# A change to a kernel

A Trainium2 kernel in raw Bass. Each change is traced through the code before it is run; then its result is given, and at the end why.

## The inputs

From the reference program:

~~~python
kernel_name = 'mk_metaformer_d4_conv_nhwc256_r2_9624d7'
~~~

The reference program's inputs, by name, type and shape:

~~~text
x: float32 [8, 32, 32, 128]
L0_conv_w1: float32 [128, 16]
L0_conv_b1: float32 [16]
L0_conv_w2: float32 [16, 128]
L0_conv_b2: float32 [128]
L0_conv_gamma: float32 [128]
L0_conv_beta: float32 [128]
L0_conv_moving_mean: float32 [128]
L0_conv_moving_var: float32 [128]
L0_ffn_gate_w: float32 [128, 8]
L0_ffn_gate_b: float32 [8]
L0_ffn_w1: float32 [8, 128, 512]
L0_ffn_b1: float32 [8, 512]
L0_ffn_w2: float32 [8, 512, 128]
L0_ffn_b2: float32 [8, 128]
L1_conv_W1: float32 [128, 32]
L1_conv_b1: float32 [32]
L1_conv_W2: float32 [32, 72]
L1_conv_b2: float32 [72]
L1_ffn_Wg: float32 [128, 8]
L1_ffn_bg: float32 [8]
L1_ffn_W1: float32 [8, 128, 512]
L1_ffn_b1: float32 [8, 512]
L1_ffn_W2: float32 [8, 512, 128]
L1_ffn_b2: float32 [8, 128]
L2_conv_base_weight: float32 [128, 128]
L2_conv_spline_weight: float32 [128, 128, 9]
L2_conv_spline_scaler: float32 [128, 128]
L2_conv_bn_base_gamma: float32 [128]
L2_conv_bn_base_beta: float32 [128]
L2_conv_bn_base_mean: float32 [128]
L2_conv_bn_base_var: float32 [128]
L2_conv_bn_spline_gamma: float32 [128]
L2_conv_bn_spline_beta: float32 [128]
L2_conv_bn_spline_mean: float32 [128]
L2_conv_bn_spline_var: float32 [128]
L2_ffn_gate_w: float32 [128, 8]
L2_ffn_gate_b: float32 [8]
L2_ffn_W1: float32 [8, 128, 256]
L2_ffn_b1: float32 [8, 256]
L2_ffn_W2: float32 [8, 256, 128]
L2_ffn_b2: float32 [8, 128]
L3_conv_W: float32 [128, 128]
L3_ffn_gate_w: float32 [128, 16]
L3_ffn_gate_b: float32 [16]
L3_ffn_w1: float32 [16, 128, 256]
L3_ffn_w2: float32 [16, 128, 256]
L3_ffn_w3: float32 [16, 256, 128]
~~~

## The kernel

This version passes the check below. Parts that the changes do not touch are left out, as marked.

~~~python
from contextlib import ExitStack
import numpy as np
import concourse.bass as bass
from concourse import mybir
ALU = mybir.AluOpType
ACT = mybir.ActivationFunctionType
AX = mybir.AxisListType
F32 = mybir.dt.float32
BF16 = mybir.dt.bfloat16
I32 = mybir.dt.int32
P = 128
C = 128
B, HH, WW = 8, 32, 32
IMG = HH * WW
N = B * IMG
NT = N // P
TPB = IMG // P
BANK = 512
ROW = C + 2
REGION = N + P
# ... lines 21 to 32 left out
        self.base = 0
class Chain:
    def __init__(self, eng, sem, before):
        self.eng, self.sem, self.before, self.n = eng, sem, before, 0
    def note(self, ins):
        self.n += 1
        ins.then_inc(self.sem.h, 1)
    def settle(self):
        self.eng.wait_ge(self.sem.h, self.before + self.n)
    def link(self, ins):
        self.note(ins)
        self.settle()
# ... lines 45 to 66 left out
class Core:
    def __init__(self, nc, ctx, ins, out):
        self.nc, self.ctx, self.ins, self.out = nc, ctx, ins, out
        self.sems = {}
        def sb(name, shape, dt=F32):
            return ctx.enter_context(nc.sbuf_tensor(name, shape, dt))
        self.sb = sb
        self.x = sb("residual", [P, NT, C])
        self.ch = sb("channel_major", [P, B * 34 * 34])
        self.rows0 = sb("rows_first_choice", [P, NT, ROW])
        self.rows1 = sb("rows_second_choice", [P, NT, ROW])
        self.wts = sb("expert_weights", [P, 12288])
        self.ps = ctx.enter_context(nc.psum_tensor("psum", [P, 8, BANK], F32))
        self.xn = self.flat(self.rows0)[:, 0:N].rearrange("p (t c) -> p t c", c=C)
        self.mixed = self.flat(self.rows1)[:, 0:N]
# ... lines 82 to 102 left out
        self.returned = nc.dram_tensor("returned", (N * 2, C), F32, kind="Internal").ap()
    @staticmethod
    def flat(t):
        return t[:].rearrange("p t c -> p (t c)")
    def sem(self, name):
        if name not in self.sems:
            self.sems[name] = Sem(self.ctx.enter_context(self.nc.semaphore(name)))
        return self.sems[name]
    def advance(self, **counts):
        for name, n in counts.items():
            self.sems[name].base += n
def constants(k):
    nc = k.nc
    s_set = k.sem("const_set")
    s_made = k.sem("const_made")
    s_x = k.sem("x_loaded")
    x_dram = k.ins["x"].rearrange("b h w c -> (b h w) c").rearrange("(t p) c -> p t c", p=P)
    with ExitStack() as ctx, nc.Block() as block:
        int_rank = ctx.enter_context(nc.sbuf_tensor("int_rank", [P, EMAX], I32))
        int_region = ctx.enter_context(nc.sbuf_tensor("int_region", [P, EMAX], I32))
        int_part = ctx.enter_context(nc.sbuf_tensor("int_part", [P, 1], I32))
        int_tile = ctx.enter_context(nc.sbuf_tensor("int_tile", [P, 144], I32))
        @block.sync
        def _(sp):
            for b in range(B):
                sp.dma_start(k.x[:, b * TPB:(b + 1) * TPB, :], x_dram[:, b * TPB:(b + 1) * TPB, :]).then_inc(s_x.h, 16)
            sp.wait_ge(s_x.h, 16 * B)
            sp.wait_ge(s_made.h, 4)
            sp.dma_start(k.dispatched[EMAX * REGION:EMAX * REGION + P, :], k.pad_rows[:]).then_inc(s_x.h, 16)
            sp.dma_start(k.dispatched[8 * REGION:8 * REGION + P, :], k.pad_rows[:]).then_inc(s_x.h, 16)
            sp.wait_ge(s_x.h, 16 * (B + 2))
        @block.vector
        def _(dve):
            dve.memset(k.ident[:], 0.0).then_inc(s_set.h, 1)
            dve.memset(k.tri[:], 1.0).then_inc(s_set.h, 1)
            dve.memset(k.ones[:], 1.0).then_inc(s_set.h, 1)
            dve.memset(k.pad_rows[:], 0.0).then_inc(s_set.h, 1)
            dve.memset(k.zeros[:], 0.0).then_inc(s_set.h, 1)
            for j, value in enumerate((1e-3, 1e-5, 1e-6, 1e-7)):
                dve.memset(k.eps[:, j:j + 1], value)
            dve.wait_ge(s_made.h, 8)
            dve.tensor_copy(k.rank[:], int_rank[:])
            dve.tensor_copy(k.region[:], int_region[:])
            dve.tensor_copy(k.partition[:], int_part[:])
            dve.tensor_copy(k.tile_no[:], int_tile[:])
        @block.gpsimd
        def _(pool):
            pool.wait_ge(s_set.h, 4)
            pool.affine_select(out=k.ident[:], in_=k.ident[:], compare_op=ALU.not_equal, fill=1.0, base=0,
                               pattern=[[-1, P]], channel_multiplier=1).then_inc(s_made.h, 1)
            pool.affine_select(out=k.tri[:], in_=k.tri[:], compare_op=ALU.is_ge, fill=0.0, base=0,
                               pattern=[[1, P]], channel_multiplier=-1).then_inc(s_made.h, 1)
            pool.iota(k.pad_rows[:].bitcast(I32)[:, C:C + 1], pattern=[[0, 1]], base=NOWHERE,
                      channel_multiplier=0).then_inc(s_made.h, 1)
            pool.iota(int_rank[:], pattern=[[-1, EMAX]], base=EMAX, channel_multiplier=0).then_inc(s_made.h, 1)
            pool.iota(int_region[:], pattern=[[REGION, EMAX]], base=-1, channel_multiplier=0).then_inc(s_made.h, 1)
            pool.iota(int_part[:], pattern=[[0, 1]], base=0, channel_multiplier=1).then_inc(s_made.h, 1)
            pool.iota(int_tile[:], pattern=[[1, 144]], base=0, channel_multiplier=0).then_inc(s_made.h, 1)
            pool.iota(k.token_id[:], pattern=[[2 * P, NT], [1, 2]], base=0, channel_multiplier=2).then_inc(s_made.h, 1)
            pool.iota(k.token_id1[:], pattern=[[P, NT]], base=0, channel_multiplier=1)
    k.advance(const_set=5, const_made=8, x_loaded=16 * (B + 2))
STAT_OPS = 6
def finish_stats(dve, k, ch, tiles=slice(0, NT)):
    mean, var4, spare = k.mean[:, tiles], k.var4[:, tiles], k.rstd[:, tiles]
    def col(j):
        return k.stats[:, tiles, j]
    ch.note(dve.tensor_tensor(mean, col(1), col(4), ALU.add))
    ch.note(dve.tensor_tensor(var4, col(1), col(4), ALU.subtract))
    ch.note(dve.tensor_tensor(spare, col(2), col(5), ALU.add))
    ch.settle()
    ch.note(dve.tensor_scalar(mean, mean, 0.5, None, ALU.mult))
    ch.link(dve.tensor_tensor(var4, var4, var4, ALU.mult))
    ch.link(dve.scalar_tensor_tensor(out=var4, in0=spare, scalar=4.0 / C, in1=var4, op0=ALU.mult, op1=ALU.add))
def norm_mixer(k, layer, spline=None, involution=None):
    nc = k.nc
    choices = FFN[layer - 1]["K"] if layer else 0
    names = ("choices_added", "norm_step", "root_ready", "rstd_ready", "norm_most", "norm_rest",
             "turned", "turned_copied", "border_cleared")
    s = {n: k.sem(n) for n in names}
    s_back = [k.sem(f"rows_back{b}") for b in range(B)]
    padded = layer <= 1
    per = min(choices, 1) + TPB
    ch4 = k.ch[:].rearrange("p (b h w) -> p b h w", b=B, h=34)
    by_scalar = (1, 2, 4, 5, 7) if spline else (3, 7)
    def when(name, n):
        return s[name].h, s[name].base + n
    with ExitStack() as ctx, nc.Block() as block:
        if choices:
            size = TPB * choices * C
            rooms = [k.wts[:, j * size:(j + 1) * size] for j in range(B - 2)]
            rooms += [k.flat(k.rows1)[:, j * size:(j + 1) * size] for j in range(2)]
            back = [r.rearrange("p (t c) -> p t c", t=TPB) for r in rooms]
            src = k.returned[0:N * choices, :].rearrange("(t p k) c -> p t (k c)", p=P, k=choices)
            @block.sync
            def _(sp):
                for b in range(B):
                    sp.dma_start(back[b], src[:, b * TPB:(b + 1) * TPB, :]).then_inc(s_back[b].h, 16)
        if involution:
            @block.gpsimd
            def _(pool):
                involution.make_gather(pool)
        if choices == 2:
            @block.gpsimd
# ... lines 206 to 213 stand in the diff
                dve.memset(k.ch[:], 0.0).then_inc(s["border_cleared"].h, 1)
            if spline:
                spline.prepare(dve)
            if involution:
                involution.prepare(dve)
            for b in range(B):
# ... lines 220 to 226 stand in the diff
                    ch.link(dve.tensor_tensor(k.x[:, tiles, :], k.x[:, tiles, :], back[b][:, :, 0:C], ALU.add))
                for t in range(b * TPB, (b + 1) * TPB):
                    ch.note(dve.bn_stats(k.stats[:, t, :], k.x[:, t, :]))
            if involution:
                involution.take_bias(dve)
            ch = Chain(dve, s["norm_step"], s["norm_step"].base + B * per)
            ch.settle()
            finish_stats(dve, k, ch)
            dve.wait_ge(*when("root_ready", 1))
            dve.reciprocal(k.rstd[:], k.rstd[:]).then_inc(s["rstd_ready"].h, 1)
            dve.wait_ge(*when("rstd_ready", 1))
            dve.scalar_tensor_tensor(out=k.var4[:], in0=k.mean[:], scalar=-1.0, in1=k.rstd[:], op0=ALU.mult,
                                     op1=ALU.mult).then_inc(s["rstd_ready"].h, 1)
            def image_range(b):
                dve.wait_ge(*when("turned_copied", b + 1))
                spline.image_range(dve, b)
            for b in range(B):
# ... lines 244 to 246 left out
                ins.then_inc(s["norm_most"].h, 1)
# ... lines 248 to 252 left out
        @block.tensor
        def _(pe):
            if spline:
                spline.turn(pe)
            if involution:
                involution.turn(pe)
            for b in range(B):
                pe.wait_ge(*when("norm_most", b + 1))
                pe.wait_ge(*when("norm_rest", b + 1))
                if b >= 2:
                    pe.wait_ge(*when("turned_copied", b - 1))
                for t in range(TPB):
                    bank, at = 2 * (b % 2) + t // 4, (t % 4) * P
                    ins = pe.transpose(k.ps[:, bank, at:at + P], k.xn[:, b * TPB + t, :], k.ident[:])
                ins.then_inc(s["turned"].h, 1)
        @block.scalar
        def _(act):
            if spline:
                spline.roots(act)
            act.wait_ge(*when("norm_step", B * per + STAT_OPS))
            act.activation(k.rstd[:], k.var4[:], ACT.Sqrt, bias=k.eps6, scale=0.25).then_inc(s["root_ready"].h, 1)
            act.wait_ge(*when("rstd_ready", 2))
            if layer == 0:
                act.wait_ge(*when("border_cleared", 1))
            def normalise(b):
                for t in (b * TPB + j for j in by_scalar):
                    ins = act.activation(k.xn[:, t, :], k.x[:, t, :], ACT.Identity, scale=k.rstd[:, t:t + 1],
                                         bias=k.var4[:, t:t + 1])
                ins.then_inc(s["norm_rest"].h, 1)
            def keep(b):
                act.wait_ge(*when("turned", b + 1))
                turned = k.ps[:, 2 * (b % 2):2 * (b % 2) + 2, :]
                if padded:
                    ins = act.activation(ch4[:, b, 1:33, 1:33], turned.rearrange("p a (h w) -> p (a h) w", w=WW), ACT.Copy)
                else:
                    ins = act.activation(k.ch[:, b * IMG:(b + 1) * IMG], turned.rearrange("p a n -> p (a n)"), ACT.Copy)
                ins.then_inc(s["turned_copied"].h, 1)
            normalise(0)
            for b in range(B):
                if b + 1 < B:
                    normalise(b + 1)
                keep(b)
    k.advance(norm_step=B * per + STAT_OPS, root_ready=1, rstd_ready=2, norm_most=B, norm_rest=B, turned=B,
              turned_copied=B)
# ... lines 297 to 303 stand in the diff
    i = k.ins
    if layer == 0:
        return i["L0_ffn_gate_w"], i["L0_ffn_gate_b"], i["L0_ffn_w1"], i["L0_ffn_b1"], i["L0_ffn_w2"], i["L0_ffn_b2"]
    if layer == 1:
        return i["L1_ffn_Wg"], i["L1_ffn_bg"], i["L1_ffn_W1"], i["L1_ffn_b1"], i["L1_ffn_W2"], i["L1_ffn_b2"]
    if layer == 2:
        return i["L2_ffn_gate_w"], i["L2_ffn_gate_b"], i["L2_ffn_W1"], i["L2_ffn_b1"], i["L2_ffn_W2"], i["L2_ffn_b2"]
    return i["L3_ffn_gate_w"], i["L3_ffn_gate_b"], i["L3_ffn_w1"], i["L3_ffn_w2"], i["L3_ffn_w3"], None
ROUTE_STATS = 1 + TPB + STAT_OPS
FIRST_IMAGES = [6, 6, 4, 6]
FIRST_TILES = [8 * 6 - 8, 16 * 6 - 16, 16 * 4 - 8, 16 * 6 - 16]
class Router:
    BANK_A, BANK_B = 6, 7
    def __init__(self, k, layer, ctx, mixed, mixed_ready, room=None, scalar_norm=False, halves=None, folded=None):
# ... lines 318 to 323 left out
        self.T = N * K // P + E
# ... lines 325 to 332 left out
        self.s = {n: k.sem(n) for n in names}
        taken = 0
        def sb(name, shape, dt=F32):
            nonlocal taken
            size = int(np.prod(shape[1:]))
            if room is None or dt == BF16 or taken + size > room.shape[1]:
                return ctx.enter_context(nc.sbuf_tensor(f"{name}_{layer}", shape, dt))[:]
            view = room[:, taken:taken + size]
            taken += size
# ... lines 342 to 366 left out
        self.ntf = sb("tiles", [P, E])
# ... lines 368 to 378 left out
        self.rows = [k.rows0, k.rows1]
    def when(self, name, n):
        return self.s[name].h, self.s[name].base + n
# ... lines 382 to 395 left out
    def load_weights(self, sp):
        for dst, src in expert_weight_loads(self.k, self.layer):
            sp.dma_start(dst, src).then_inc(self.s["weights_loaded"].h, 16)
# ... lines 399 to 407 left out
    def turn_back(self, pe, b):
# ... lines 409 to 413 left out
        sem, n = self.mixed_ready(b)
        pe.wait_ge(sem.h, n)
# ... lines 416 to 422 left out
    def turn_rows(self, pe, b):
        pe.wait_ge(*self.when("rows_ready", b + 1))
        for t in range(TPB):
            bank, at = (self.BANK_A, self.BANK_B)[t // 4], (t % 4) * P
            ins = pe.transpose(self.k.ps[:, bank, at:at + P], self.k.rows0[:, b * TPB + t, 0:C], self.k.ident[:])
# ... lines 428 to 449 left out
        ch = Chain(dve, self.s["route_reset"], self.s["route_reset"].base)
# ... lines 451 to 465 left out
    def add_half(self, dve, b, h):
        k = self.k
        ch = Chain(dve, self.s["add_step"], self.s["add_step"].base + b * self.stat_ops + h * (1 + TPB // 2))
        dve.wait_ge(*self.mixed_ready(b, h))
        tiles = slice(b * TPB + h * TPB // 2, b * TPB + (h + 1) * TPB // 2)
        xs = k.x[:, tiles, :].rearrange("p t c -> p (t c)")
        ch.link(dve.tensor_tensor(xs, xs, self.halves(h), ALU.add))
        for t in range(tiles.start, tiles.stop):
            ch.note(dve.bn_stats(k.stats[:, t, :], k.x[:, t, :]))
        return ch
    def add(self, dve, b):
        if self.halves:
            ch = self.add_half(dve, b, 1)
            ch.settle()
            finish_stats(dve, self.k, ch, slice(b * TPB, (b + 1) * TPB))
            return
        k, tiles = self.k, slice(b * TPB, (b + 1) * TPB)
        ch = Chain(dve, self.s["add_step"], self.s["add_step"].base + b * self.stat_ops)
        if self.folded:
            dve.wait_ge(*self.when("sum_kept", b + 1))
        else:
            dve.wait_ge(*self.when("mix_turned", b + 1))
            xs = k.x[:, tiles, :].rearrange("p t c -> p (t c)")
            both = k.ps[:, self.BANK_A:self.BANK_B + 1, :].rearrange("p a n -> p (a n)")
            ch.link(dve.tensor_tensor(xs, xs, both, ALU.add))
# ... lines 491 to 493 left out
        finish_stats(dve, k, ch, tiles)
        assert ch.n == self.stat_ops
    def norm(self, dve, b):
        k, tiles = self.k, slice(b * TPB, (b + 1) * TPB)
        dve.wait_ge(*self.when("route_root", b + 1))
        dve.reciprocal(k.rstd[:, tiles], k.rstd[:, tiles]).then_inc(self.s["route_rstd"].h, 1)
        dve.wait_ge(*self.when("route_rstd", b + 1))
        for t in range(b * TPB, (b + 1) * TPB):
            ins = dve.tensor_scalar(k.rows0[:, t, 0:C], k.x[:, t, :], k.mean[:, t:t + 1], k.rstd[:, t:t + 1],
# ... lines 503 to 505 left out
    def invert(self, dve, b):
        k, tiles = self.k, slice(b * TPB, (b + 1) * TPB)
        dve.wait_ge(*self.when("route_root", b + 1))
        dve.reciprocal(k.rstd[:, tiles], k.rstd[:, tiles]).then_inc(self.s["route_rstd"].h, 1)
        dve.wait_ge(*self.when("route_rstd", 2 * b + 1))
        dve.scalar_tensor_tensor(out=k.var4[:, tiles], in0=k.mean[:, tiles], scalar=-1.0, in1=k.rstd[:, tiles],
                                 op0=ALU.mult, op1=ALU.mult).then_inc(self.s["route_rstd"].h, 1)
        self.address(dve, b)
    def address(self, dve, b):
        k, tiles = self.k, slice(b * TPB, (b + 1) * TPB)
        for c in range(self.K):
            src = k.token_id1[:, tiles] if self.K == 1 else k.token_id[:, tiles, c]
            dve.tensor_copy(self.rows[c][:].bitcast(I32)[:, tiles, C], src)
# ... lines 519 to 521 left out
        ch = Chain(dve, self.s["choose_step"], self.s["choose_step"].base + b * self.choose_ops)
# ... lines 523 to 545 left out
    def place(self, dve, b):
        k, E, K, f = self.k, self.E, self.K, self.f
        oh, pos, tmp, exo, wsum = self.oh, self.pos, self.tmp, self.exo, self.wsum
        tiles = slice(b * TPB, (b + 1) * TPB)
        ch = Chain(dve, self.s["place_step"], self.s["place_step"].base + b * self.place_ops)
# ... lines 551 to 573 left out
        dve.tensor_copy(k.rows0[:, tiles, C + 1], w0).then_inc(self.s["slots_ready"].h, 1)
        if K == 2:
            dve.tensor_tensor(k.rows1[:, tiles, C + 1], w0, exo[:, :, E], ALU.mult).then_inc(self.s["slots_ready"].h, 1)
# ... lines 577 to 583 left out
        ch.note(dve.scalar_tensor_tensor(out=self.seg_tmp[:, 0, 0:n], in0=here, scalar=mine, in1=self.seg_step[:, 0:n],
                                         op0=ALU.is_le, op1=ALU.mult, accum_out=tile))
        ch.link(dve.scalar_tensor_tensor(out=self.seg_tmp[:, 1, 0:n], in0=here, scalar=mine, in1=jumps,
                                         op0=ALU.is_le, op1=ALU.mult, accum_out=row))
# ... lines 588 to 593 left out
        ch = Chain(dve, self.s["plan_step"], self.s["plan_step"].base)
# ... lines 595 to 605 left out
        ch = Chain(dve, self.s["plan_step"], self.s["plan_step"].base + self.plan_ops)
# ... lines 607 to 615 left out
        ch.link(dve.scalar_tensor_tensor(out=start[:, E:n], in0=whole, scalar=float(P), in1=start[:, 0:E], op0=ALU.mult,
                                         op1=ALU.add))
        ch.note(dve.tensor_tensor_scan(self.seg_end[:], self.seg_ones[:], self.seg_len[:], 0.0, ALU.mult, ALU.add))
        ch.link(dve.tensor_tensor(jump[:], start[:, 1:n + 1], start[:, 0:n], ALU.subtract))
        ch.link(dve.scalar_tensor_tensor(out=jump[:], in0=self.seg_len[:], scalar=float(-P), in1=jump[:], op0=ALU.mult,
                                         op1=ALU.add))
# ... lines 622 to 626 left out
    def keep_sum(self, act, b):
        k, tiles = self.k, slice(b * TPB, (b + 1) * TPB)
        act.wait_ge(*self.when("mix_turned", b + 1))
        bank = self.fold_bank(b)
        act.activation(k.x[:, tiles, :].rearrange("p t c -> p (t c)"),
                       k.ps[:, bank:bank + 2, :].rearrange("p a n -> p (a n)"), ACT.Copy).then_inc(self.s["sum_kept"].h, 1)
    def root(self, act, b):
        k, tiles = self.k, slice(b * TPB, (b + 1) * TPB)
        act.wait_ge(*self.when("add_step", (b + 1) * self.stat_ops))
        act.activation(k.rstd[:, tiles], k.var4[:, tiles], ACT.Sqrt, bias=k.eps5,
                       scale=0.25).then_inc(self.s["route_root"].h, 1)
    def normalise(self, act, b):
        k = self.k
        act.wait_ge(*self.when("route_rstd", 2 * b + 2))
        for t in range(b * TPB, (b + 1) * TPB):
            ins = act.activation(k.rows0[:, t, 0:C], k.x[:, t, :], ACT.Identity, scale=k.rstd[:, t:t + 1],
                                 bias=k.var4[:, t:t + 1])
        ins.then_inc(self.s["rows_ready"].h, 1)
    def keep_rows(self, act, b):
        k, tiles = self.k, slice(b * TPB, (b + 1) * TPB)
# ... lines 647 to 651 left out
        if self.K == 2:
            act.activation(k.rows1[:, tiles, 0:C], k.rows0[:, tiles, 0:C], ACT.Copy).then_inc(self.s["rows_copied"].h, 1)
# ... lines 654 to 665 left out
    def slots_known(self, pool, b):
        K = self.K
# ... lines 668 to 691 left out
    def done(self):
        E, K = self.E, self.K
        self.k.advance(mix_turned=0 if self.halves else B, sum_kept=B if self.folded else 0, add_step=B * self.stat_ops, route_root=B,
# ... lines 695 to 699 left out
def expert_weight_loads(k, layer):
    f = FFN[layer]
    E, F = f["E"], f["F"]
    _, _, w1, b1, w2, b2 = ffn_inputs(k, layer)
# ... lines 704 to 711 left out
def expert_weight_views(k, layer):
# ... lines 713 to 715 left out
    first = k.wts[:, 0:E * wide].rearrange("p (e f) -> p e f", e=E)
    second = k.wts[:, E * wide:E * wide + E * F].rearrange("p (e j c) -> p e j c", e=E, j=F // P)
# ... lines 718 to 725 left out
class Experts:
    PSX, PSH, PSY = 0, 2, 4
    HB = 4
    def __init__(self, k, layer, ctx, route, load_next=None):
# ... lines 730 to 733 left out
        self.T = N * K // P + E
# ... lines 735 to 743 left out
        self.s = {n: k.sem(n) for n in names}
        self.s_row = [k.sem(f"slot_rows{r}") for r in range(RING)]
        self.s_out = [k.sem(f"results_sent{r}") for r in range(RING)]
# ... lines 747 to 749 left out
        def room(rows, a, n):
# ... lines 751 to 753 left out
            return k.flat((k.rows0, k.rows1)[rows])[:, at:at + a * n].rearrange("p (a n) -> p a n", n=n)
# ... lines 755 to 757 left out
        if f["guard"]:
            self.gm = room(0, 6, C)
            self.carry = ctx.enter_context(nc.sbuf_tensor("guard_carry", [P, 2], F32))
        if self.b2 is not None:
            self.b2rows, self.wb = room(0, E, C), room(0, 4, C)
            self.bcol = ctx.enter_context(nc.sbuf_tensor(f"bias_columns_{layer}", [P, E * J], F32))
    def when(self, name, n):
        return self.s[name].h, self.s[name].base + n
# ... lines 766 to 769 left out
    def weights_here(self, eng):
        sem = self.k.sem("weights_loaded")
        eng.wait_ge(sem.h, sem.base + self.loads)
    def tiles(self, eng, step):
# ... lines 774 to 790 left out
    def sync(self, sp):
        k, route = self.k, self.route
        def load(t, u):
            row = sp.value_load(k.tile_row[0:1, bass.ds(t, 1)], min_val=0, max_val=self.E * REGION)
            if past(t, RING):
                sp.wait_ge(self.s_out[u].h, self.s_out[u].base + (t - u) * (16 // RING))
# ... lines 797 to 829 left out
    def tensor(self, pe):
# ... lines 831 to 852 left out
        back, rows, gate, rank = self.tail["pe"]
# ... lines 854 to 874 left out
        self.tiles(pe, step)
        result(self.T - 2, (self.T - 2) % RING)
        result(self.T - 1, (self.T - 1) % RING)
    def scalar(self, act):
# ... lines 879 to 885 left out
        def activate(t, u):
# ... lines 887 to 897 left out
            for j in range(self.J):
                cols = slice(j * P, (j + 1) * P)
# ... lines 900 to 928 left out
        self.tiles(act, step)
    def vector(self, dve):
# ... lines 931 to 947 left out
        def scale(t, u):
            dve.wait_ge(*self.when("y_ready", t + 1))
            if past(t, RING):
                dve.wait_ge(self.s_out[u].h, self.s_out[u].base + (t - u) * (16 // RING))
# ... lines 952 to 973 left out
        add, norm, choose, place, plan = self.tail["dve"]
# ... lines 975 to 1002 left out
        self.tiles(dve, step)
# ... lines 1004 to 1007 left out
    def gpsimd(self, pool):
        k, route, T = self.k, self.route, self.T
        last = pool.to_reg(N * self.K - 1)
        start = self.tail["send"]
        for t in range(T):
# ... lines 1013 to 1019 left out
            pool.indirect_dma_start(
                out=k.returned[0:N * self.K, :],
                out_offset=bass.IndirectOffsetOnAxis(ap=self.rt[:, u, C:C + 1].bitcast(I32), axis=0),
                in_=self.ys[:, u, :], in_offset=None, bounds_check=last, oob_is_err=False).then_inc(self.s_out[u].h, 16)
        for u in range(RING):
            pool.wait_ge(self.s_out[u].h, self.s_out[u].base + 16 * self.uses[u])
    def done(self):
        k, T = self.k, self.T
        k.advance(x_turned=T, x_copied=T, w_copied=0 if self.vector_copies else T, hidden_ready=T, act_ready=T,
                  y_ready=T, y_read=T, weights_loaded=self.loads)
        if self.gated:
            k.advance(gated_ready=T)
        if self.guard:
            k.advance(guard_step=3 * T, y_guarded=T)
        if self.b2 is not None:
            k.advance(bias_columns=16, bias_rows=16, bias_weighted=T)
        for r in range(RING):
            self.s_row[r].base += 16 * self.uses[r]
            self.s_out[r].base += 16 * self.uses[r]
def load_columns(sp, sem, dst, vectors):
    for j, v in enumerate(vectors):
        sp.dma_start(dst[:, j:j + 1], v.rearrange("(c a) -> c a", a=1)).then_inc(sem.h, 16)
def mixer_fractal(k, load_next):
    nc, i = k.nc, k.ins
    RED = i["L0_conv_w1"].shape[1]
    names = ("mix_loaded", "mix_v", "mix_range", "mix_allmax", "mix_logs", "mix_contrast", "mix_squares", "mix_energy",
             "mix_sq1", "mix_bn", "mix_prep", "mix_zeroed", "mix_mm", "mix_excite", "mix_sig", "mix_root", "mix_excited", "mix_sim", "mix_used", "mix_minus")
    s = {n: k.sem(n) for n in names}
    def when(name, n):
        return s[name].h, s[name].base + n
# ... lines 1050 to 1053 left out
    slope = k.flat(k.rows0).rearrange("p (b n) -> p b n", b=B)[:, :, 0:IMG]
    energy = k.mixed.rearrange("p (b n) -> p b n", b=B)
    with ExitStack() as ctx, nc.Block() as block:
        def sb(name, shape, dt=F32):
            return ctx.enter_context(nc.sbuf_tensor(name, shape, dt))
# ... lines 1059 to 1112 left out
        def _(sp):
            load_columns(sp, s["mix_loaded"], vec, [i["L0_conv_b2"], i["L0_conv_gamma"], i["L0_conv_beta"],
                                                    i["L0_conv_moving_mean"], i["L0_conv_moving_var"]])
            sp.dma_start(w1[:], i["L0_conv_w1"]).then_inc(s["mix_loaded"].h, 16)
            sp.dma_start(w2[:], i["L0_conv_w2"]).then_inc(s["mix_loaded"].h, 16)
            sp.dma_start(b1[:], i["L0_conv_b1"].rearrange("(c a) -> c a", a=1)).then_inc(s["mix_loaded"].h, 16)
            sp.wait_ge(*when("mix_loaded", 16 * 8))
            sp.wait_ge(*when("mix_logs", 4 * B))
            ex.sync_early(sp)
            route.load_gate(sp)
            route.load_weights(sp)
            ex.sync(sp)
# ... lines 1125 to 1129 left out
        def _(dve):
# ... lines 1131 to 1226 left out
        @block.gpsimd
        def _(pool):
            pool.wait_ge(*when("mix_range", 1))
            pool.partition_all_reduce(rngall[:].rearrange("p a b -> p (a b)"), rng[:].rearrange("p a b -> p (a b)"), P,
                                      bass.bass_isa.ReduceOp.max).then_inc(s["mix_allmax"].h, 1)
            route.send_most(pool)
            ex.gpsimd(pool)
        @block.scalar
        def _(act):
# ... lines 1236 to 1315 left out
        @block.tensor
        def _(pe):
# ... lines 1318 to 1355 left out
class InvolutionWeights:
# ... lines 1357 to 1359 left out
    def __init__(self, k, ctx):
# ... lines 1361 to 1366 left out
        def sb(name, shape, dt=F32):
            return ctx.enter_context(nc.sbuf_tensor(name, shape, dt))
        TAPS, GROUPS = self.TAPS, self.GROUPS
        self.used = used = 2 * FFN[1]["E"] * FFN[1]["F"]
        spans = k.wts[:, used:used + TAPS * C].bitcast(BF16).rearrange("p (x n) -> p x n", x=2)
        self.span_a, self.span_b = spans[:, 0], spans[:, 1]
        self.gather = k.wts[:, used + TAPS * C:used + 2 * TAPS * C].rearrange("p (t c) -> p t c", t=TAPS)
        spare, temporary, last = k.flat(k.rows0)[:, N:], k.flat(k.rows1)[:, 2 * IMG:], k.wts[:, 12288 - 2 * P:]
# ... lines 1375 to 1382 left out
        self.s = {n: k.sem(n) for n in ("inv_loaded", "inv_prep", "inv_bias", "inv_ones")}
    def when(self, name, n):
        return self.s[name].h, self.s[name].base + n
    def load(self, sp):
        i, RED, sem = self.k.ins, self.RED, self.s["inv_loaded"]
        for g in range(4):
            rows = slice(RED * g, RED * (g + 1))
            sp.dma_start(self.w2[rows, :], i["L1_conv_W2"]).then_inc(sem.h, 16)
            sp.dma_start(self.b1[rows, :], i["L1_conv_b1"].rearrange("(c a) -> c a", a=1)).then_inc(sem.h, 16)
        sp.dma_start(self.w1[:], i["L1_conv_W1"]).then_inc(sem.h, 16)
        sp.dma_start(self.b2row[:], i["L1_conv_b2"].rearrange("(a c) -> a c", a=1)).then_inc(sem.h, 16)
        sp.wait_ge(*self.when("inv_loaded", self.loads))
    def prepare(self, dve):
# ... lines 1396 to 1398 left out
        ch = Chain(dve, s["inv_prep"], s["inv_prep"].base + 1)
# ... lines 1400 to 1404 left out
        for x, parts in ((3, (0, 1, 0, 1)), (4, (2, 0, 2, 1))):
            for g, part in enumerate(parts):
                rows = slice(RED * g, RED * (g + 1))
                ch.note(dve.tensor_copy(w2p[rows, x, :], w2p[rows, part, :]))
        ch.settle()
        for p, dst, src in ((1, self.bias_row, self.b2row[:]), (P, self.span_a, w2p[:, 3, :]), (P, self.span_b, w2p[:, 4, :])):
            for g in range(GROUPS):
                ins = dve.tensor_copy(
                    dst[:, g * GC * TAPS:(g + 1) * GC * TAPS].rearrange("p (c t) -> p c t", t=TAPS),
                    src[:, g * TAPS:(g + 1) * TAPS].unsqueeze(1).to_broadcast([p, GC, TAPS]))
# ... lines 1415 to 1424 left out
    def make_gather(self, pool):
        s, gather, TAPS = self.s, self.gather, self.TAPS
        pool.memset(gather, 1.0).then_inc(s["inv_ones"].h, 1)
        pool.wait_ge(*self.when("inv_ones", 1))
        pool.affine_select(out=gather, in_=gather, compare_op=ALU.is_ge, fill=0.0, base=0,
                           pattern=[[P, TAPS], [-TAPS, C]], channel_multiplier=1).then_inc(s["inv_ones"].h, 1)
        pool.wait_ge(*self.when("inv_ones", 2))
        pool.affine_select(out=gather, in_=gather, compare_op=ALU.is_ge, fill=0.0, base=TAPS - 1,
                           pattern=[[-P, TAPS], [TAPS, C]], channel_multiplier=-1).then_inc(s["inv_ones"].h, 1)
def mixer_involution(k, weights, load_next):
    nc, i = k.nc, k.ins
    RED, TAPS, GROUPS, GC = weights.RED, weights.TAPS, weights.GROUPS, weights.GC
# ... lines 1437 to 1440 left out
    s = {n: k.sem(n) for n in names}
    def when(name, n):
        return s[name].h, s[name].base + n
    ch4 = k.ch[:].rearrange("p (b h w) -> p b h w", b=B, h=34)
    with ExitStack() as ctx, nc.Block() as block:
        def sb(name, shape, dt=F32):
            return ctx.enter_context(nc.sbuf_tensor(name, shape, dt))
        tail = slice(7 * TPB * ROW, 7 * TPB * ROW + 2 * BANK)
        hidden_parts = k.flat(k.rows0)[:, tail].bitcast(BF16).rearrange("p (x a n) -> p x a n", x=2, a=2)
        hid_a, hid_b = hidden_parts[:, 0], hidden_parts[:, 1]
        rest = sb("hidden_rest", [P, BANK])
        prods = [k.flat(k.rows1)[:, tail][:, 0:BANK], k.flat(k.rows1)[:, tail][:, BANK:2 * BANK]]
        left = weights.used + 2 * TAPS * C
        mixed_first = k.wts[:, left:left + IMG]
        prods.append(k.wts[:, left + IMG:left + IMG + BANK])
# ... lines 1456 to 1458 left out
        route = Router(k, 1, ctx, mixed, lambda b: (s["inv_stored"], s["inv_stored"].base + 2 * (b + 1)))
        ex = Experts(k, 1, ctx, route, load_next)
        @block.sync
        def _(sp):
            ex.sync_early(sp)
            route.load_gate(sp)
            route.load_weights(sp)
            ex.sync(sp)
        def window(b, half, dy, dx):
            return ch4[:, bass.ds(b, 1), 16 * half + dy:16 * half + dy + 16, dx:dx + WW].rearrange("p a h w -> p (a h) w")
        @block.gpsimd
        def _(pool):
            route.send_most(pool)
            ex.gpsimd(pool)
        @block.tensor
        def _(pe):
# ... lines 1475 to 1480 left out
            def kernel_entries(b, n):
# ... lines 1482 to 1486 left out
                cols = slice(tap * P, (tap + 1) * P)
# ... lines 1488 to 1511 left out
        @block.scalar
        def _(act):
            def bias(b, half):
                h = 2 * b + half
                act.wait_ge(*when("inv_hidden", h + 1))
                if b:
                    act.wait_ge(*when("inv_kernel", (b - 1) * PER + (half + 1) * TAPS))
                act.activation(hid_a[:, half, :], k.ps[:, 0, :], ACT.Identity, bias=b1[:]).then_inc(s["inv_part"].h, 1)
                act.wait_ge(*when("inv_part", 5 * h + 1))
                act.activation(hid_b[0:RED, half, :], hid_a[0:RED, half, :], ACT.Copy).then_inc(s["inv_part"].h, 1)
                act.wait_ge(*when("inv_rest", 3 * h + 1))
                act.activation(hid_b[RED:2 * RED, half, :], rest[RED:2 * RED, :], ACT.Copy).then_inc(s["inv_part"].h, 1)
                act.activation(hid_a[2 * RED:P, half, :], rest[2 * RED:P, :], ACT.Copy).then_inc(s["inv_part"].h, 1)
                act.activation(hid_b[2 * RED:3 * RED, half, :], rest[2 * RED:3 * RED, :], ACT.Copy).then_inc(s["inv_part"].h, 1)
            def store(b, half):
                act.wait_ge(*when("inv_sum", b * PER + (half + 1) * TAPS))
                act.activation(mixed(b)[:, half * BANK:(half + 1) * BANK], k.ps[:, 4 + half, :],
                               ACT.Copy).then_inc(s["inv_stored"].h, 1)
            bias(0, 0)
            for b in range(B):
                if b:
                    route.root(act, b - 1)
                bias(b, 1)
                if b:
                    route.keep_rows(act, b - 1)
                store(b, 0)
                if b:
                    route.exp(act, b - 1)
                if b + 1 < B:
                    bias(b + 1, 0)
                store(b, 1)
            ex.scalar(act)
        @block.vector
        def _(dve):
# ... lines 1546 to 1552 left out
            def third(b, half):
                dve.wait_ge(*when("inv_part", 5 * (2 * b + half) + 5))
                g1, g3 = slice(RED, 2 * RED), slice(3 * RED, P)
# ... lines 1556 to 1578 left out
class SplineWeights:
# ... lines 1580 to 1583 left out
    def __init__(self, k, ctx):
# ... lines 1585 to 1587 left out
        def sb(name, shape, dt=F32):
            return ctx.enter_context(nc.sbuf_tensor(name, shape, dt))
        self.base_w = sb("base_w", [P, C])
        late = k.flat(k.rows1)[:, 6 * TPB * ROW:]
# ... lines 1592 to 1600 left out
        self.s = {n: k.sem(n) for n in ("spl_loaded", "spl_const", "spl_step", "spl_root", "spl_combined", "spl_wturned",
                                        "spl_ranged")}
    def when(self, name, n):
        return self.s[name].h, self.s[name].base + n
    def load(self, sp):
        i, sem = self.k.ins, self.s["spl_loaded"]
        load_columns(sp, sem, self.vec, [i[f"L2_conv_bn_{a}_{b}"] for a in ("base", "spline")
                                         for b in ("gamma", "beta", "mean", "var")])
        sp.dma_start(self.base_w[:], i["L2_conv_base_weight"]).then_inc(sem.h, 16)
        sp.dma_start(self.spw[:], i["L2_conv_spline_weight"]).then_inc(sem.h, 16)
        sp.dma_start(self.scl[:], i["L2_conv_spline_scaler"]).then_inc(sem.h, 16)
        sp.wait_ge(*self.when("spl_loaded", 16 * 11))
    def prepare(self, dve):
        k, KN, TERMS, BENDS = self.k, self.KN, self.TERMS, self.BENDS
        spw, scl, combined, bn, level, vec = self.spw, self.scl, self.combined, self.bn, self.level, self.vec
        room = k.flat(k.rows0)
        junk = room[:, 0:KN * C]
        slopes = room[:, KN * C:(KN + 4) * C].rearrange("p (c t) -> p c t", t=4)
        ch = Chain(dve, self.s["spl_step"], self.s["spl_step"].base)
# ... lines 1620 to 1628 left out
        ch.note(dve.scalar_tensor_tensor(out=combined[:, 1:TERMS, :].rearrange("p t c -> p c t"), in0=spw[:, :, 5:8],
                                         scalar=-2.0, in1=spw[:, :, 1:4], op0=ALU.mult, op1=ALU.add))
        ch.settle()
        ch.note(dve.tensor_reduce(combined[:, 0, :], slopes, AX.X, ALU.add))
        ch.note(dve.scalar_tensor_tensor(out=junk.rearrange("p (c t) -> p c t", t=KN), in0=spw[:], scalar=1.0,
                                         in1=self.at_zero[:].unsqueeze(1).to_broadcast([P, C, KN]), op0=ALU.mult,
                                         op1=ALU.mult, accum_out=level[:, 0:1]))
# ... lines 1636 to 1642 left out
        ch.note(dve.scalar_tensor_tensor(out=level[:, 0:1], in0=level[:, 0:1], scalar=bn[:, 1, 1:2], in1=bn[:, 1, 2:3],
                                         op0=ALU.mult, op1=ALU.add))
# ... lines 1645 to 1661 left out
def mixer_spline(k, weights):
# ... lines 1663 to 1666 left out
    s = {n: k.sem(n) for n in names}
    def when(name, n):
        return s[name].h, s[name].base + n
    with ExitStack() as ctx, nc.Block() as block:
        def sb(name, shape, dt=F32):
            return ctx.enter_context(nc.sbuf_tensor(name, shape, dt))
# ... lines 1673 to 1675 left out
        room = k.wts[:, used:used + 8 * IMG].rearrange("p (a n) -> p a n", n=IMG)
        hats, silu = room[:, 0:2 * BENDS, :], room[:, 2 * BENDS:2 * BENDS + 2, :]
        route = Router(k, 2, ctx, lambda b: k.ch[:, b * IMG:(b + 1) * IMG],
                       lambda b: (s["spl_mixed"], s["spl_mixed"].base + b + 1))
        ex = Experts(k, 2, ctx, route)
        @block.sync
        def _(sp):
            ex.sync_early(sp)
            route.load_gate(sp)
            route.load_weights(sp)
            ex.sync(sp)
        @block.gpsimd
        def _(pool):
            route.send_most(pool)
            ex.gpsimd(pool)
        def basis(b):
            return hats[:, BENDS * (b % 2):BENDS * (b % 2 + 1), :]
        @block.vector
        def _(dve):
# ... lines 1695 to 1729 left out
        @block.scalar
        def _(act):
            act.wait_ge(s["spl_v"].h, s["spl_v"].base + k.spline_pre)
            act.wait_ge(*weights.when("spl_wturned", 1))
            for t in range(TERMS):
                act.activation(spt[:, t, :], k.ps[:, weights.BANK, t * P:(t + 1) * P], ACT.Identity,
                               scale=rng[:, 2:3]).then_inc(s["spl_wcopied"].h, 1)
            for b in range(B):
                if b:
                    route.root(act, b - 1)
                act.wait_ge(*when("spl_base", b + 1))
                if b >= 2:
                    act.wait_ge(*when("spl_mixed", b - 1))
                act.activation(silu[:, b % 2, :], k.ps[:, 0:2, :].rearrange("p a n -> p (a n)"), ACT.Silu, scale=bn[:, 0, 1:2],
                               bias=bn[:, 0, 2:3]).then_inc(s["spl_silu"].h, 1)
                if b:
                    route.keep_rows(act, b - 1)
                    route.exp(act, b - 1)
            ex.scalar(act)
        @block.tensor
        def _(pe):
# ... lines 1751 to 1783 left out
def mixer_attention(k):
# ... lines 1785 to 1787 left out
    s = {n: k.sem(n) for n in names}
    def when(name, n):
        return s[name].h, s[name].base + n
    xft = k.ch[:, 0:N]
# ... lines 1792 to 1794 left out
    with ExitStack() as ctx, nc.Block() as block:
        def sb(name, shape, dt=F32):
            return ctx.enter_context(nc.sbuf_tensor(name, shape, dt))
        w = sb("att_w", [P, C])
        ssq = sb("att_norms", [P, NT])
        val = k.flat(k.rows1).rearrange("p (b n) -> p b n", b=B)[:, :, 0:IMG]
        route = Router(k, 3, ctx, None, lambda b, h: when("att_y", b * PER + (h + 1) * KEYS),
                       halves=lambda h: k.ps[:, 4 + h, :])
        ex = Experts(k, 3, ctx, route)
        work = sb("att_work", [P, 4, BANK])
        rel = work[:, 0:3, :]
        late = k.flat(k.rows0)[:, 7 * TPB * ROW:7 * TPB * ROW + 2 * BANK]
        r2 = [work[:, 3, :], late[:, 0:BANK], late[:, BANK:2 * BANK]]
        unused0, unused1 = (work[:, a:a + 2, :].rearrange("p a (t c) -> p (a t) c", c=C) for a in (0, 2))
        @block.sync
        def _(sp):
            sp.dma_start(w[:], i["L3_conv_W"]).then_inc(s["att_loaded"].h, 16)
            sp.wait_ge(*when("att_loaded", 16))
            ex.sync_early(sp)
            route.load_gate(sp)
            route.load_weights(sp)
            ex.sync(sp)
        @block.gpsimd
        def _(pool):
            route.send_most(pool)
            ex.gpsimd(pool)
        @block.scalar
        def _(act):
            def norms(b):
                for t in range(b * TPB, (b + 1) * TPB, 2):
                    ins = act.activation(unused0[:, t // 2 % 8, :], k.xn[:, t, :], ACT.Square, accum_out=ssq[:, t:t + 1])
                ins.then_inc(s["att_sq"].h, 1)
            def root(b):
                v = ssq[:, b * TPB:(b + 1) * TPB]
                act.wait_ge(*when("att_norm", 2 * b + 1))
                act.activation(v, v, ACT.Sqrt).then_inc(s["att_root"].h, 1)
            def values(b, u):
                act.wait_ge(*when("att_value", b + 1))
                act.activation(val[:, b, :], k.ps[:, 4 + 2 * u:6 + 2 * u, :].rearrange("p a n -> p (a n)"),
                               ACT.Copy).then_inc(s["att_vcopied"].h, 1)
                act.wait_ge(*when("att_turned", b + 1))
                act.activation(xft[:, b * IMG:(b + 1) * IMG], k.ps[:, 2 * u:2 * u + 2, :].rearrange("p a n -> p (a n)"),
                               ACT.Copy).then_inc(s["att_copied"].h, 1)
            norms(0)
            for b in range(B):
                if b + 1 < B:
                    norms(b + 1)
                root(b)
                if b:
                    values(b - 1, (b - 1) % 2)
            values(B - 1, 1)
            for g in range(STEPS):
                act.wait_ge(*when("att_sim", g + 1))
                if g >= 3:
                    act.wait_ge(*when("att_square", g - 2))
                act.activation(rel[:, g % 3, :], k.ps[:, g % 4, :], ACT.Relu).then_inc(s["att_relu"].h, 1)
                route.scalar_between(act, g // PER, g % PER, (4, 9, 12))
            ex.scalar(act)
        @block.vector
        def _(dve):
# ... lines 1855 to 1885 left out
        @block.tensor
        def _(pe):
# ... lines 1888 to 1919 left out
                ins.then_inc(s["att_y"].h, 1)
            for g in range(3):
                sim(g)
            for g in range(STEPS):
                if g + 3 < STEPS:
                    sim(g + 3)
                gather(g)
                route.tensor_between(pe, g // PER, g % PER, (1, 7, 9, 12))
            ex.tensor(pe)
    ex.done()
    route.done()
def finish(k):
    nc = k.nc
    s_add, s_out = k.sem("last_added"), k.sem("stored")
    src = k.returned[:].rearrange("(t p k) c -> p t (k c)", p=P, k=2)
    dst = k.out.rearrange("b h w c -> (b h w) c").rearrange("(t p) c -> p t c", p=P)
    with ExitStack() as ctx, nc.Block() as block:
        buf = [k.flat(k.rows0)[:, 0:4 * TPB * 2 * C].rearrange("p (b t c) -> p b t c", b=4, t=TPB),
               k.flat(k.rows1)[:, 0:4 * TPB * 2 * C].rearrange("p (b t c) -> p b t c", b=4, t=TPB)]
        s_each = [k.sem(f"rows_back{b}") for b in range(B)]
        @block.sync
        def _(sp):
            for b in range(B):
                sp.dma_start(buf[b // 4][:, b % 4], src[:, b * TPB:(b + 1) * TPB, :]).then_inc(s_each[b].h, 16)
            for b in range(B):
                sp.wait_ge(s_add.h, 2 * (b + 1))
                sp.dma_start(dst[:, b * TPB:(b + 1) * TPB, :], k.x[:, b * TPB:(b + 1) * TPB, :]).then_inc(s_out.h, 16)
            sp.wait_ge(s_out.h, 16 * B)
        @block.vector
        def _(dve):
            for b in range(B):
                dve.wait_ge(s_each[b].h, s_each[b].base + 16)
                xs = k.x[:, b * TPB:(b + 1) * TPB, :]
                for c in range(2):
                    dve.tensor_tensor(xs, xs, buf[b // 4][:, b % 4, :, c * C:(c + 1) * C], ALU.add).then_inc(s_add.h, 1)
                    dve.wait_ge(s_add.h, 2 * b + c + 1)
def build(nc, ins, out):
    with ExitStack() as ctx:
        k = Core(nc, ctx, ins, out)
        constants(k)
        norm_mixer(k, 0)
        involution = InvolutionWeights(k, ctx)
        mixer_fractal(k, involution.load)
        norm_mixer(k, 1, involution=involution)
        with ExitStack() as spline_ctx:
            weights = SplineWeights(k, spline_ctx)
            mixer_involution(k, involution, weights.load)
            norm_mixer(k, 2, weights)
            mixer_spline(k, weights)
# ... lines 1969 to 1995 left out
~~~

## The check

Each version is built for the chip and then run in the instruction-level simulator with its race detector on. The run must end, and the outputs must be finite and agree with the reference within bounds. A version can fail by a data race, a semaphore race, a deadlock, NaN or inf, wrong values, a read of memory that it has not written, or a refusal by the build. The simulator fills memory that was never written with NaN and refuses most reads of bytes that still belong to an earlier tile.

## Change 1, to the kernel above

~~~diff
--- before.py
+++ after.py
@@ -206,8 +206,8 @@
             def _(pool):
                 for b in range(B):
                     pool.wait_ge(s_back[b].h, s_back[b].base + 16)
-                    pool.tensor_tensor(back[b][:, :, 0:C], back[b][:, :, 0:C], back[b][:, :, C:2 * C],
-                                       ALU.add).then_inc(s["choices_added"].h, 1)
+                    pool.dma_start(k.x[:, b * TPB:(b + 1) * TPB, :], src[:, b * TPB:(b + 1) * TPB, C:2 * C],
+                                   accum_op=ALU.add).then_inc(s["choices_added"].h, 16)
         @block.vector
         def _(dve):
             if layer == 0:
@@ -220,7 +220,7 @@
                 ch = Chain(dve, s["norm_step"], s["norm_step"].base + b * per)
                 tiles = slice(b * TPB, (b + 1) * TPB)
                 if choices == 2:
-                    dve.wait_ge(*when("choices_added", b + 1))
+                    dve.wait_ge(*when("choices_added", 16 * b + 16))
                 elif choices:
                     dve.wait_ge(s_back[b].h, s_back[b].base + 16)
                 if choices:
@@ -297,7 +297,7 @@
     for b in range(B):
         s_back[b].base += 16 if choices else 0
     if choices == 2:
-        k.advance(choices_added=B)
+        k.advance(choices_added=16 * B)
     if layer == 0:
         k.advance(border_cleared=1)
 def ffn_inputs(k, layer):
~~~

### Trace

1. Hunks in order.
   - Pool loop of `norm_mixer`, when `choices == 2`: the SBUF `tensor_tensor` that summed both halves of `back[b]` becomes a `pool.dma_start` with `accum_op=ALU.add`. It goes from DRAM `src[:, 8 tiles, C:2 * C]` into `k.x[:, b * TPB:(b + 1) * TPB, :]`, and `choices_added` rises by 16.
   - Vector loop: the wait becomes `when("choices_added", 16 * b + 16)`.
   - Tail: `k.advance(choices_added=16 * B)`.

2. Operand shapes and legality. TPB = 1024/128 = 8. `src` is `"(t p k) c -> p t (k c)"` with k=2, so its last dimension is 256, and `C:2 * C` is the second choice. Source and destination are both [128, 8, 128] in F32, with no cast. The Trainium skill ties accumulate during DMA to the GpSimd software path, and the issuer is `pool`. Destination elements are each named once. The operand form is legal.

3. Is the arithmetic complete? The DMA adds the second choice into `k.x`. The vector line `tensor_tensor(k.x[:, tiles, :], k.x[:, tiles, :], back[b][:, :, 0:C], ALU.add)` adds the first, which the old pool add had merged. The sum is x + c1 + c0, and only rounding order changes. Nothing is dropped or added twice.

4. Are the read bytes ready? `returned` is filled by the indirect DMAs of `Experts.gpsimd`, which ends with `pool.wait_ge(self.s_out[u].h, self.s_out[u].base + 16 * self.uses[u])` for each ring slot, so the rows have landed before the next block. `back[b]` arrives by SP DMA on `s_back[b]`. Pool still waits for `s_back[b].base + 16` before issuing, so a correctly attributed completion of accumulate b also covers the vector read of `back[b]`.

5. Semaphore totals. Eight trips give 8 × 16 = 128. The last vector wait is 16 × 7 + 16 = 128, and the advance is 16 × 8 = 128. Later uses start from the right base, and every wait can be reached. `norm_step` still counts `per` = 1 + 8 per image, so its waits keep their values. No deadlock follows from these counts.

6. Can different increments meet one vector wait? On trip 0 pool waits for `s_back[0]`, issues accumulate 0 and goes on. On trip 1 it waits for `s_back[1]` and issues accumulate 1. No line waits on `choices_added` in the pool loop. All eight SP loads are issued without waits between them, so `s_back[1]` may already be full. Accumulates 0 and 1 can therefore be in flight together, both raising `choices_added`.

7. Does sharing the Pool queue close this? The Trainium skill's DMA page says the 16 increments come from engines that finish independently, that two DMAs in flight on one semaphore can let a wait for an earlier one pass early, and that there should be one semaphore per in-flight slot. For example, 15 increments of accumulate 0 plus one of accumulate 1 make 16, meeting the vector wait for b=0 while one engine's share of image 0 is outstanding. Queue order does not repair it.

8. Middle and last trips. For b=3 the wait is 64. Accumulates 0 to 3 give 64, but accumulates 4 to 7 may supply some of it, since pool only needs `s_back[4]` to `s_back[7]`. For b=7 the wait is 128, which needs everything, so only this last wait is unambiguous. The first seven are ambiguous.

9. What follows on memory? After an early pass, the vector engine reads and writes `k.x` image 0 while accumulate 0 is still reading and writing those bytes. An accumulate reads its destination and writes later, so one addition could be lost. This data race is a consequence of the ambiguous wait. With a correct completion it would not exist: the vector engine touches image b only after its wait, and different images are disjoint tiles of `k.x`.

10. Other neighbours. The old pool add left the vector engine sole writer of `k.x` in this block; now the DMA also writes it, with only `choices_added` between them. `involution.make_gather` writes its `gather` view in `k.wts`, not `k.x`.

11. Weighing. Shapes, arithmetic, totals and operand rules close. What stays open is seven intermediate waits on one semaphore raised by up to eight unordered DMAs. The wait is the root fault, with the `k.x` overlap behind it. The forecast is a semaphore race at `choices_added`; a data race on `k.x` is the next candidate.

Verdict before the run: it fails with a semaphore race (chance of passing: 12 in 100).

### Result

The version failed with a semaphore race.

~~~text
SemaphoreRace: DVE (I-27700) waits for semaphore $103 choices_added >= 16, which can be met by Pool (I-27641) (incremented it to 16) and also by Pool (I-27655) (incremented it to 128): on hardware the wait may pass after either.
~~~

## Trying a fix

Steps 6 to 8 found this. Pool I-27641, incrementing to 16, is accumulate 0; I-27655, incrementing to 128, is accumulate 7, and DVE I-27700 is the b=0 wait on `choices_added`. Each accumulate must complete before the next is issued; one Pool wait supplies that without more semaphores.

~~~diff
--- before.py
+++ after.py
@@ -209,4 +209,5 @@
                     pool.dma_start(k.x[:, b * TPB:(b + 1) * TPB, :], src[:, b * TPB:(b + 1) * TPB, C:2 * C],
                                    accum_op=ALU.add).then_inc(s["choices_added"].h, 16)
+                    pool.wait_ge(*when("choices_added", 16 * b + 16))
         @block.vector
         def _(dve):
~~~

Accumulate b+1 is issued only after the count reaches 16 * b + 16, so its increments follow those that the vector wait for image b counts. The eight waits end at 128, as `advance` expects, and need nothing from the vector engine, so no cycle arises. Image tiles of `k.x` stay disjoint. The remaining risk is a fault hidden behind the first, or the changed rounding order altering a close routing choice; both seem small. Chance of passing: 87 in 100.

The patched version passed the check.

The run confirms that the added Pool wait clears the race and that the totals and the changed rounding order hold, though the patched version was not run on a chip. The cause's "Each accumulate must complete before the next is issued" is too strong: as far as order goes, a semaphore for each image would also do. The patch thus adds more order than needed, and gives up overlap among the eight accumulates.

## Why change 1 failed

The deciding rule comes from the Trainium skill's DMA page: only a DMA's full count shows that its data landed, so increments of a later DMA must not be able to fill it. Before the change, each Pool compute instruction added a single 1 on completion, on a strict FIFO queue.

A chip would be exposed too: that page reports stale reads from this sharing, and a vector write to `k.x` between an accumulate's read and its write could be lost (not run).

The trace in hindsight. Steps 6 and 7 decided it, and they hold: the pool loop had no wait on `choices_added`, and 15 + 1 = 16 is a mixed way to meet the first wait. Step 8's 64 and 128 recount correctly.

Step 4's landing of `returned` before this block leans on blocks running one after another, which no printed line shows. Step 9's overlap on `k.x` follows from the early pass but was not reported. In the patched version the vector engine still adds into `k.x`, but only after that image's accumulate has completed.

To carry over. When a compute instruction that raises a semaphore by 1 is replaced by a DMA that raises it by 16, look, for each wait on that semaphore, at the increments that the wait does not count. Each of them must be ordered after the wait, or after the increments that the wait counts. Where two such DMAs can be in flight with neither order, give each its own semaphore, add the missing order, or wait for their total.
